# Layer norm, merged value-output projection and top-2 expert feed-forward with residual

A Trainium2 kernel in raw Bass for eight cores, and a series of changes to it. Each change is traced through the code, then its result is given.

Each core normalises 16 tiles of 128 tokens, merges the value and output weights into `wm`, adds the projection to `x` and stores the sum as `base`. The vector engine picks two experts per token and builds index tables; indirect DMAs then gather the tokens, sorted by expert, into 39 tiles. Eight passes apply the first expert weights, bias and Gelu and store the result in `hT`; eight more apply the second weights, and the vector engine accumulates masked results in `yt`, which are scattered to `z` and combined with `base`. SBUF regions are reused by hand: `b1s` lies over `wv` and `wm`, `vr` and `bx` over the weight ring, and `yt` over `xt`, `b1s` and the staging area. All order between the five queues comes from explicit semaphores.

## The inputs

The reference program's inputs, by name, type and shape, before any split over the cores:

~~~text
L0_attn_x: float32 [8, 2048, 1024]
L0_attn_w_in: float32 [3072, 1024]
L0_attn_b_in: float32 [3072]
L0_attn_w_out: float32 [1024, 1024]
L0_attn_b_out: float32 [1024]
L0_ffn_router_w: float32 [8, 1024]
L0_ffn_w1: float32 [8, 4096, 1024]
L0_ffn_b1: float32 [8, 4096]
L0_ffn_w2: float32 [8, 1024, 4096]
L0_ffn_b2: float32 [8, 1024]
~~~

## The kernel

This version passes the check below.

~~~python
import numpy as np
import concourse.bass as bass
import concourse.mybir as mybir
from concourse.bass_utils import run_bass_kernel_spmd
F32 = mybir.dt.float32
BF16 = mybir.dt.bfloat16
I32 = mybir.dt.int32
U32 = mybir.dt.uint32
AF = mybir.ActivationFunctionType
ALU = mybir.AluOpType
AX = mybir.AxisListType.X
T = 2048
D = 1024
NH = 16
E = 8
F = 4096
NTT = 16
NR = 32
NT = 39
NP = 8
RING = 9
PIECE = 1024
GT = 3
NG = NT // GT
GH = 4
NGH = (NT + GH - 1) // GH
NHL = 3
EPS = 1e-5
NXB = 15
MERGES = (0, 0, 0, 0, 0, 0, 0, 0, 0, 0, 1, 2, 1, 2, 1, 2)
ROUND = 1.5 * 2.0 ** 23
RANK_END = (16, 33, NT, NT, NT, NT, NT, NT)
def build_nc():
    nc = bass.Bass("TRN2", target_bir_lowering=False)
    def ext(name, shape, kind="ExternalInput", dtype=F32):
        return nc.dram_tensor(name, shape, dtype, kind=kind).ap()
    d_x = ext("x", [T, D])
    d_wv = ext("wv", [D, D])
    d_wo = ext("wo", [D, D])
    d_bo = ext("bo", [1, D])
    d_b2 = ext("b2", [E, D])
    d_w1 = ext("w1p", [E, NP, 4, 128, PIECE])
    d_w2 = ext("w2p", [E, NP, 4, 128, PIECE])
    d_b1 = ext("b1p", [8, E * 512])
    d_iden = ext("iden", [128, 128])
    d_misc = ext("misc", [128, 200])
    d_cst = ext("cst", [128, 193])
    d_out = ext("out", [T, D], "ExternalOutput")
    d_xn = ext("xn", [T, D], "Internal", BF16)
    d_h = ext("hT", [8, 128, NT * 512], "Internal", BF16)
    d_z = ext("z", [2 * T, D], "Internal")
    d_base = ext("base", [T, D], "Internal")
    lo = 16512
    o_ring = lo
    o_xt = o_ring + RING * 8192
    o_b1 = o_xt + NT * 2048
    o_stg = o_b1 + 2 * 16384
    o_small = o_stg + 18432
    def at(name, cols, dtype, offset):
        return nc.alloc_sbuf_tensor_at(name, [128, cols], dtype, offset=offset).ap()
    xt = at("xt", NT * 1024, BF16, o_xt)
    yt = at("yt", NR * 1024, F32, o_xt)
    o_wr = [o_ring + i * RING * 2048 for i in range(4)]
    wr = [at("wr%d" % i, RING * 1024, BF16, o_wr[i]) for i in range(4)]
    b1s = [at("b1s%d" % i, E * 512, F32, o_b1 + i * 16384) for i in range(2)]
    hb = [at("hb%d" % i, 512, F32, o_stg + i * 2048) for i in range(3)]
    hg = [at("hg%d" % i, 512, BF16, o_stg + 6144 + i * 1024) for i in range(3)]
    hts = [at("hts%d" % i, GT * 512, BF16, o_stg + 9216 + i * 3072) for i in range(3)]
    def o_bx(c, a):
        return o_wr[c] + (0 if c % 2 and a == 3 else (1 + c % 2 + 2 * a) * 2048)
    bx = [at("bx%d" % i, 1024, F32, o_bx(*divmod(i, 4))) for i in range(NTT)]
    xb = [at("xb%d" % i, 1024, F32, o_xt + 7 * 2048 + i * 4096) for i in range(NTT)]
    xnb = [at("xnb%d" % i, 1024, BF16, o_xt + i * 2048) for i in range(7)]
    xnb += [at("xnb%d" % (7 + i), 1024, BF16, o_wr[i // 2] + i % 2 * 2048) for i in range(8)]
    xnF_all = at("xnF", 4 * RING * 1024, BF16, o_ring).rearrange("p (a n) -> p a n", a=4)
    wv = at("wv_sb", 8 * 1024, BF16, o_b1)
    wm = at("wm_sb", 8 * 1024, BF16, o_b1 + 16384)
    wo = at("wo_sb", 8 * 1024, BF16, o_stg)
    brow = at("brow", 1024, BF16, o_stg + 16384)
    wmap = at("wmap", T, BF16, o_stg)
    o_scr = [o + 2 * 2048 for o in o_wr]
    scr = [at("scr%d" % i, 128, F32, o_scr[0] + i * 512) for i in range(8)]
    wide = at("wide", 1024, F32, o_scr[0])
    bo = at("bo_sb", 1024, BF16, o_scr[0] + 4096)
    oh = [at("oh%d" % k, 16 * 128, BF16, o_scr[1 + k]) for k in range(2)]
    th0 = at("th0", 16 * NR, BF16, o_scr[1] + 4096)
    wmb = at("wmb", 16 * 17, BF16, o_scr[1] + 5120)
    idp = [at("idp%d" % k, 16 * (2 + k) * NR, BF16, o_scr[3] + k * 2048) for k in range(2)]
    def idp_part(k, a):
        return idp[k].rearrange("p (i a t) -> p i a t", i=16, a=2 + k)[:, :, a]
    th = [th0.rearrange("p (i t) -> p i t", i=16), idp_part(1, 2)]
    def xnF(c, t0, n):
        o = 5 * 1024 + (c % 2) * T + t0
        return xnF_all[:, c // 2, o:o + n]
    pos_small = [o_small]
    def small(name, cols, dtype):
        size = cols * (2 if dtype is BF16 else 4)
        a = at(name, cols, dtype, pos_small[0])
        pos_small[0] += (size + 31) // 32 * 32
        return a
    tab = small("tab", (NP + 1) * 40, I32)
    etab = small("etab", 40, I32)
    ytab = small("ytab", 40, I32)
    er = small("er", 8, I32)
    gate = small("gate", 32, F32)
    mask = small("mask", 40, F32)
    zidx = small("zidx", NR, I32)
    iden = small("iden", 128, BF16)
    idx = small("idx", 40, I32)
    o_h0 = pos_small[0]
    o_vr = [o + c % 2 * 2048 for c, o in enumerate(o_wr)]
    vr = [at("vr%d" % c, 8 * PIECE, BF16, o_vr[c]) for c in range(4)]
    hld = [at("hld%d" % i, GH * 512, BF16, o) for i, o in enumerate(
        (o_h0, o_wr[0] + 8 * 2048, o_wr[2] + 8 * 2048))]
    assert o_h0 + GH * 1024 <= 229344
    misc = small("misc_sb", 200, BF16)
    rout, bvc, tri = misc[:, 0:64], misc[:, 64:72], misc[:, 72:200]
    ones = small("ones", 128, BF16)
    cst = small("cst_sb", 193, F32)
    w8, io8, tix, cp = cst[:, 0:8], cst[:, 8:16], cst[:, 16:56], cst[:, 56:64]
    i128, pidx = cst[:, 64:192], cst[:, 192:193]
    Mb = small("Mb", 128, BF16)
    eps = small("eps", 1, F32)
    bst = [small("bst%d" % i, 12, F32) for i in range(3)]
    mv = [small("mv%d" % i, 2, F32) for i in range(3)]
    lv = [small("lv%d" % i, 1, F32) for i in range(3)]
    rs = [small("rs%d" % i, 1, F32) for i in range(3)]
    mx1, mx2, f1, f2, dif, exd = [small(n, 16, F32) for n in ("mx1", "mx2", "f1", "f2", "dif", "exd")]
    ne, key, rk, bt, en, fe, it, ib, fb = [
        small(n, 8, F32) for n in ("ne", "key", "rk", "bt", "en", "fe", "it", "ib", "fb")]
    G = small("G", 64, F32)
    Gt = small("Gt", 64, F32)
    rt = small("rt", 40, F32)
    xp = small("xp", 40, F32)
    tau = small("tau", 40, F32)
    tauc = small("tauc", 40, F32)
    ixq = small("ixq", 48, F32)
    erf = small("erf", 8, F32)
    zf = small("zf", NR, F32)
    posf = small("posf", 32, F32)
    posd = small("posd", 32, F32)
    posm = small("posm", 32, F32)
    assert pos_small[0] <= 229344, pos_small[0]
    ps = nc.alloc_psum_tensor("ps", [128, 4096], F32).ap()
    bank = [ps[:, i * 512:(i + 1) * 512] for i in range(8)]
    lg = bank[2][:, 0:128]
    tot = bank[2][:, 128:256]
    ixp = bank[2][:, 256:352]
    pre = bank[7][:, 0:128]
    pair = [ps[:, 5 * 512:7 * 512], ps[:, 0:1024]]
    quad = [ps[:, i * 1024:(i + 1) * 1024] for i in (3, 0, 1, 2)]
    wmp = ps[:, 0:1024].bitcast(BF16)
    sem = nc.alloc_semaphore
    s_id0 = sem("identity_landed")
    s_mi = sem("small_weights_landed")
    s_cst = sem("constants_landed")
    s_wv = sem("wv_landed")
    s_wo = sem("wo_landed")
    s_x = [sem("x%d_landed" % i) for i in range(NTT)]
    s_xst = [sem("xn%d_stored" % i) for i in range(NXB)]
    s_xs = [sem("xs%d_landed" % i) for i in range(NG)]
    s_b2 = sem("b2_landed")
    s_b1 = [sem("b1%d_landed" % i) for i in range(2)]
    s_w = [sem("w1_%d_landed" % i) for i in range(RING)]
    s_v = [sem("w2_%d_landed" % i) for i in range(8)]
    s_bs = [sem("base%d_stored" % i) for i in range(NTT)]
    s_hs = [sem("h%d_stored" % i) for i in range(3)]
    s_hl = [sem("h%d_landed" % i) for i in range(NHL)]
    s_zs = [sem("z%d_scattered" % i) for i in range(4)]
    s_zl = [sem("z%d_landed" % i) for i in range(NTT)]
    s_os = sem("out_stored")
    s_tr = sem("xn_transposed")
    s_lg = sem("logits_done")
    s_mg = sem("wm_done")
    s_wt = sem("wmap_transposed")
    s_rt = sem("counts_done")
    s_ix = sem("rows_summed")
    s_op = sem("attention_done")
    s_tx = sem("xs_transposed")
    s_mm = sem("ffn_tile_done")
    s_tp = sem("h_transposed")
    s_xf = sem("xnF_evicted")
    s_me = sem("wm_evicted")
    s_wE = sem("wmap_evicted")
    s_ip = sem("row_parts_done")
    s_ln = sem("ln_done")
    s_rs = sem("rstd_done")
    s_ex = sem("exp_done")
    s_xe = sem("xt_evicted")
    s_ge = sem("gelu_done")
    s_dv = sem("dve_step")
    s_ms = sem("memsets_done")
    s_vr = sem("var_done")
    s_xn = sem("xn_done")
    s_lc = sem("logits_copied")
    s_df = sem("top2_diff_done")
    s_M = sem("choices_done")
    s_wm = sem("bias_weights_done")
    s_er = sem("ranks_done")
    s_th = sem("tile_hot_done")
    s_oh = sem("slot_hot_done")
    s_id = sem("rows_done")
    s_tb = sem("tables_done")
    s_oe = sem("base_added")
    s_hb = sem("bias_added")
    s_hc = sem("hT_copied")
    s_yv = sem("y_cleared_by_v")
    s_ya = sem("y_added")
    s_cm = sem("combined")
    s_yz = sem("y_cleared")
    def ring_slot(i):
        return [w[:, i * PIECE:(i + 1) * PIECE] for w in wr]
    def tile_no(p, t):
        return p * NT + t
    def drop(eng, *values):
        for a in values:
            eng.free_register(eng.to_reg(a))
    def x_tile(t):
        return xt[:, t * 1024:(t + 1) * 1024]
    def y_tile(t):
        return yt[:, t * 1024:(t + 1) * 1024]
    def piece_free(q):
        p, r = divmod(q - RING, 8)
        return tile_no(p, RANK_END[r])
    with nc.Block() as blk:
        @blk.gpsimd
        def _(g):
            g.dma_start(iden, d_iden).then_inc(s_id0, 16)
            g.dma_start(misc, d_misc).then_inc(s_mi, 16)
            g.dma_start(bo[0:1, :], d_bo).then_inc(s_mi, 16)
            g.dma_start(brow[1:E + 1, :], d_b2).then_inc(s_b2, 16)
            g.dma_start(brow[E + 1:2 * E + 1, :], d_b2).then_inc(s_b2, 16)
            for c in range(4):
                g.dma_start(wv[:, c * 2048:(c + 1) * 2048].rearrange("p (c n) -> p c n", c=2),
                            d_wv[c * 256:(c + 1) * 256].rearrange("(c p) n -> p c n", p=128)
                            ).then_inc(s_wv, 16)
            for c in range(4):
                g.dma_start(wo[:, c * 2048:(c + 1) * 2048].rearrange("p (c n) -> p c n", c=2),
                            d_wo[c * 256:(c + 1) * 256].rearrange("(c p) n -> p c n", p=128)
                            ).then_inc(s_wo, 16)
            regs = [g.alloc_register("er%d" % r) for r in range(8)]
            def load(d_w, parts, landed, p, r, which=range(4)):
                e = g.snap(regs[r], min_val=0, max_val=E - 1)
                at_e = e * (NP * 4 * 128 * PIECE)
                for i in which:
                    g.dma_start(parts[i], d_w[bass.ds(e, 1), p, i].rearrange("a p n -> p (a n)")
                                ).then_inc(landed, 16)
                    k = p * 4 + i
                    if k:
                        at_i = at_e + k * 128 * PIECE
                        drop(g, at_i * 4, at_i)
                    else:
                        drop(g, at_e * 4)
                drop(g, at_e, e)
            def load_piece(q):
                load(d_w1, ring_slot(q % RING), s_w[q % RING], q // 8, q % 8)
            def load_piece2(P, r, which=range(4)):
                i = (r + 1) % 8
                load(d_w2, [a[:, i * PIECE:(i + 1) * PIECE] for a in vr], s_v[r], P, r, which)
            def gather_x(t):
                if t >= 7 and t % 2 == 1:
                    g.wait_ge(s_bs[(t - 7) // 2], 16)
                g.indirect_dma_start(
                    out=x_tile(t), out_offset=None, in_=d_xn,
                    in_offset=bass.IndirectOffsetOnAxis(ap=idx[:, t:t + 1].bitcast(U32), axis=0)
                ).then_inc(s_xs[t // GT], 16)
            g.wait_ge(s_er, 1)
            g.reg_load(regs, er[0:1, 0:8])
            g.wait_ge(s_tr, NTT)
            for b in range(NXB):
                g.wait_ge(s_xst[b], 16 * ((NTT - b + NXB - 1) // NXB))
            load_piece(0)
            load_piece(1)
            g.wait_ge(s_id, 1)
            for t in range(7):
                gather_x(t)
            g.wait_ge(s_tb, 1)
            for q in (2, 3, 4):
                load_piece(q)
                for t in range(8 * q - 9, 8 * q - 1):
                    gather_x(t)
            for t in range(31, NT):
                gather_x(t)
            for q in (5, 6, 7, 8):
                load_piece(q)
            for q in range(RING, 8 * NP):
                g.wait_ge(s_mm, piece_free(q))
                load_piece(q)
            for t in range(NT + 1):
                for r in range(8):
                    if t == (RANK_END[r - 1] if r else 0):
                        g.wait_ge(s_mm, tile_no(NP - 1, t))
                        load_piece2(0, r, (0, 2))
                    if t == RANK_END[r]:
                        g.wait_ge(s_mm, tile_no(NP - 1, t))
                        load_piece2(0, r, (1, 3))
                if t >= 2 and t % 2 == 0:
                    g.wait_ge(s_mm, tile_no(NP - 1, t))
                    g.memset(y_tile(t // 2 - 1), 0.0).then_inc(s_yz, 1)
            for P in range(1, NP):
                for r in range(8):
                    g.wait_ge(s_mm, NP * NT + tile_no(P - 1, RANK_END[r]))
                    load_piece2(P, r)
            for t in range(NR):
                g.wait_ge(s_ya, tile_no(NP - 1, min(t + 8, NT)))
                g.indirect_dma_start(
                    out=d_z, out_offset=bass.IndirectOffsetOnAxis(
                        ap=zidx[:, t:t + 1].bitcast(U32), axis=0),
                    in_=y_tile(t), in_offset=None,
                    bounds_check=2 * T - 1, oob_is_err=False).then_inc(s_zs[t // 8], 16)
        @blk.sync
        def _(sy):
            sy.dma_start(cst, d_cst).then_inc(s_cst, 16)
            def load_b1(p):
                sy.dma_start(b1s[p % 2], d_b1[p:p + 1, :].to_broadcast([128, E * 512])
                             ).then_inc(s_b1[p % 2], 16)
            def load_h(m):
                P, j = divmod(m, NGH)
                n = min(GH, NT - j * GH) * 512
                sy.dma_start(hld[m % NHL][:, 0:n], d_h[P, :, j * GH * 512:j * GH * 512 + n]
                             ).then_inc(s_hl[m % NHL], 16)
            def store_xn(i):
                sy.wait_ge(s_xn, i + 1)
                sy.dma_start(d_xn[i * 128:(i + 1) * 128, :], xnb[i % NXB]).then_inc(s_xst[i % NXB], 16)
            for i in range(NTT):
                if i == 6:
                    sy.wait_ge(s_wv, 16 * 4)
                if i == 10:
                    sy.wait_ge(s_wo, 16 * 4)
                sy.dma_start(xb[i], d_x[i * 128:(i + 1) * 128, :]).then_inc(s_x[i], 16)
            for i in range(NTT):
                store_xn(i)
            for i in range(NTT):
                sy.wait_ge(s_oe, i + 1)
                sy.dma_start(d_base[i * 128:(i + 1) * 128, :], xb[i]).then_inc(s_bs[i], 16)
                if i == 3:
                    sy.wait_ge(s_mg, 16)
                    load_b1(0)
            sy.wait_ge(s_op, NTT)
            load_b1(1)
            for p in range(8):
                for j in range(NG):
                    m = p * NG + j
                    if m == NP * NG - 1:
                        sy.wait_ge(s_mm, NP * NT)
                        for i in range(1, NHL):
                            load_h(i)
                    sy.wait_ge(s_hc, GT * (m + 1))
                    sy.dma_start(d_h[p, :, j * GT * 512:(j + 1) * GT * 512], hts[m % 3]
                                 ).then_inc(s_hs[m % 3], 16)
                    if j == 0 and 1 <= p < 7:
                        sy.wait_ge(s_hb, tile_no(p, 0))
                        load_b1(p + 1)
                    if j == 0 and p == 7:
                        for b in range(3):
                            sy.wait_ge(s_hs[b], 16 * ((NG - b + 2) // 3))
                        load_h(0)
            for m in range(NHL, NP * NGH):
                if m == (NP - 1) * NGH:
                    for b in range(3):
                        sy.wait_ge(s_hs[b], 16 * ((NP * NG - b + 2) // 3))
                P, j = divmod(m - NHL, NGH)
                sy.wait_ge(s_mm, NP * NT + tile_no(P, min(GH * (j + 1), NT)))
                load_h(m)
            for i in range(NTT):
                sy.wait_ge(s_bs[i], 16)
            def load_base(i):
                sy.dma_start(bx[i], d_base[i * 128:(i + 1) * 128, :]).then_inc(s_x[i], 16)
            for i in range(0, NTT, 4):
                load_base(i)
            sy.wait_ge(s_mm, 2 * NP * NT)
            for i in range(NTT):
                if i % 4:
                    load_base(i)
            for i in range(4):
                sy.wait_ge(s_zs[i], 16 * 8)
            for i in range(NTT):
                sy.dma_start(yt[:, i * 2048:(i + 1) * 2048].rearrange("p (k n) -> p k n", k=2),
                             d_z.rearrange("(k t) n -> t k n", k=2)[i * 128:(i + 1) * 128]
                             ).then_inc(s_zl[i], 16)
            for i in range(NTT):
                sy.wait_ge(s_cm, i + 1)
                sy.dma_start(d_out[i * 128:(i + 1) * 128, :], bx[i]).then_inc(s_os, 16)
            sy.wait_ge(s_os, 16 * NTT)
        @blk.scalar
        def _(s):
            s.wait_ge(s_ms, 1)
            s.wait_ge(s_cst, 16)
            def evict_m(g):
                dblk, j = divmod(g, 2)
                s.wait_ge(s_mg, g + 1)
                s.activation(wm[:, dblk * 1024 + j * 512:dblk * 1024 + (j + 1) * 512],
                             bank[3 + g % 2], AF.Identity).then_inc(s_me, 1)
            def rstd(tt):
                s.wait_ge(s_vr, tt + 1)
                if tt >= 3:
                    s.wait_ge(s_xn, tt - 2)
                s.activation(lv[tt % 3], mv[tt % 3][:, 1:2], AF.Ln, bias=eps).then_inc(s_ln, 1)
                s.wait_ge(s_ln, tt + 1)
                s.activation(rs[tt % 3], lv[tt % 3], AF.Exp, scale=-0.5).then_inc(s_rs, 1)
            rstd(0)
            rstd(1)
            for tt in range(NTT):
                if tt + 2 < NTT:
                    rstd(tt + 2)
                s.wait_ge(s_tr, tt + 1)
                s.activation(
                    xnF_all[:, :, 5 * 1024:9 * 1024].rearrange("p a (c t) -> p a c t", c=2)[
                        :, :, :, tt * 128:(tt + 1) * 128],
                    bank[tt % 2].bitcast(BF16).rearrange("p (a c t) -> p a c t", a=4, c=2),
                    AF.Identity).then_inc(s_xf, 1)
                for g in range(sum(MERGES[:tt]), sum(MERGES[:tt + 1])):
                    evict_m(g)
            n = sum(MERGES)
            for g in range(n, n + 4):
                evict_m(g)
            s.wait_ge(s_df, 1)
            s.activation(exd, dif, AF.Exp).then_inc(s_ex, 1)
            for g in range(n + 4, 16):
                evict_m(g)
            s.wait_ge(s_mg, 17)
            s.activation(brow[0:1, :], ps[0:1, 3 * 512:5 * 512], AF.Identity).then_inc(s_me, 1)
            s.wait_ge(s_wt, 1)
            s.activation(wmap[0:17, :], wmp[0:17, :], AF.Identity).then_inc(s_wE, 1)
            for k in range(2):
                s.wait_ge(s_th, k + 1)
                s.activation(idp_part(k, 1), th[k], AF.Identity, scale=pidx).then_inc(s_ip, 1)
            def evict_x(t):
                s.wait_ge(s_tx, t + 1)
                s.activation(x_tile(t), bank[6 + t % 2].bitcast(BF16), AF.Identity).then_inc(s_xe, 1)
            def gelu(n):
                s.wait_ge(s_hb, n + 1)
                if n >= 3:
                    s.wait_ge(s_tp, n - 2)
                s.activation(hg[n % 3], hb[n % 3], AF.Gelu).then_inc(s_ge, 1)
            evict_x(0)
            evict_x(1)
            for n in range(8 * NT):
                if n + 2 < NT:
                    evict_x(n + 2)
                gelu(n)
        @blk.vector
        def _(v):
            steps = 0
            def step(inst):
                nonlocal steps
                inst.then_inc(s_dv, 1)
                steps += 1
                v.wait_ge(s_dv, steps)
            step(v.memset(ones, 1.0))
            step(v.memset(wmb, 1.0))
            step(v.memset(ixq, 0.0))
            v.memset(eps, EPS).then_inc(s_ms, 1)
            def stats(tt):
                x, b = xb[tt], bst[tt % 3]
                v.wait_ge(s_x[tt], 16)
                v.bn_stats(b[:, 0:6], x[:, 0:512])
                step(v.bn_stats(b[:, 6:12], x[:, 512:1024]))
                v.bn_aggr(mv[tt % 3], b).then_inc(s_vr, 1)
            stats(0)
            stats(1)
            for tt in range(NTT):
                if tt + 2 < NTT:
                    stats(tt + 2)
                v.wait_ge(s_rs, tt + 1)
                if tt >= NXB:
                    v.wait_ge(s_tr, tt - NXB + 1)
                    v.wait_ge(s_xst[tt % NXB], 16 * (tt // NXB))
                v.tensor_scalar(xnb[tt % NXB], xb[tt], mv[tt % 3][:, 0:1],
                                rs[tt % 3], ALU.subtract, ALU.mult).then_inc(s_xn, 1)
            def te_view(a):
                return a.rearrange("p (t e) -> p t e", t=16)
            def over_e(a):
                return a.unsqueeze(2).to_broadcast([128, 16, 8])
            def over_t(a):
                return a.unsqueeze(1).to_broadcast([128, 16, 8])
            Lc, tm, m1, m2, L2, sA, sB, pr = scr
            v.wait_ge(s_cst, 16)
            v.wait_ge(s_lg, NTT)
            v.tensor_copy(Lc, lg).then_inc(s_lc, 1)
            v.wait_ge(s_lc, 1)
            def first_max(src, mx, f, m):
                step(v.reduce_max(mx, te_view(src), axis=AX))
                step(v.tensor_tensor(te_view(tm), te_view(src), over_e(mx), ALU.is_equal))
                step(v.tensor_tensor(te_view(tm), te_view(tm), over_t(w8), ALU.mult))
                step(v.reduce_max(f, te_view(tm), axis=AX))
                step(v.tensor_tensor(te_view(m), over_t(w8), over_e(f), ALU.is_equal))
            first_max(Lc, mx1, f1, m1)
            step(v.scalar_tensor_tensor(L2, m1, -1e30, Lc, ALU.mult, ALU.add))
            first_max(L2, mx2, f2, m2)
            v.tensor_tensor(dif, mx2, mx1, ALU.subtract).then_inc(s_df, 1)
            v.tensor_tensor(Mb, m1, m2, ALU.add).then_inc(s_M, 1)
            v.wait_ge(s_ex, 1)
            g1, g2 = gate[:, 0:16], gate[:, 16:32]
            step(v.tensor_scalar_add(dif, exd, 1.0))
            step(v.reciprocal(g1, dif))
            step(v.tensor_tensor(g2, exd, g1, ALU.mult))
            wmv = wmb.rearrange("p (i e) -> p i e", e=17)
            step(v.tensor_tensor(te_view(tm), te_view(m1), over_e(g1), ALU.mult))
            step(v.tensor_tensor(te_view(pr), te_view(m2), over_e(g2), ALU.mult))
            step(v.tensor_tensor(tm, tm, pr, ALU.add))
            step(v.tensor_copy(wmv[:, :, 1:9], te_view(tm)))
            v.tensor_tensor(wmv[:, :, 9:17], te_view(tm), wmv[:, :, 1:9], ALU.subtract).then_inc(s_wm, 1)
            tots = L2
            v.wait_ge(s_rt, 1)
            step(v.tensor_copy(tots, tot))
            src, dst = tots, sA
            for k in (1, 2, 4, 8):
                step(v.tensor_tensor(dst[:, 8 * k:128], src[:, 8 * k:128], src[:, 0:128 - 8 * k], ALU.add))
                step(v.tensor_copy(dst[:, 0:8 * k], src[:, 0:8 * k]))
                src, dst = dst, (sB if dst is sA else sA)
            cum = src
            step(v.tensor_copy(ne, cum[:, 120:128]))
            step(v.scalar_tensor_tensor(key, ne, 8.0, w8, ALU.mult, ALU.add))
            Gv = G.rearrange("p (a b) -> p a b", a=8)
            Gtv = Gt.rearrange("p (a b) -> p a b", a=8)
            step(v.tensor_tensor(Gv, key.unsqueeze(1).to_broadcast([128, 8, 8]),
                                 key.unsqueeze(2).to_broadcast([128, 8, 8]), ALU.is_gt))
            step(v.tensor_tensor(Gtv, Gv, ne.unsqueeze(1).to_broadcast([128, 8, 8]), ALU.mult))
            step(v.reduce_sum(bt, Gtv, axis=AX))
            step(v.reduce_sum(rk, Gv, axis=AX))
            Gt1 = Gt[0:1].rearrange("p (a b) -> p a b", a=8)
            step(v.tensor_tensor(Gt1, rk[0:1].unsqueeze(1).to_broadcast([1, 8, 8]),
                                 io8[0:1].unsqueeze(2).to_broadcast([1, 8, 8]), ALU.is_equal))
            step(v.tensor_tensor(Gt1, Gt1, io8[0:1].unsqueeze(1).to_broadcast([1, 8, 8]), ALU.mult))
            step(v.reduce_sum(erf[0:1], Gt1, axis=AX))
            v.tensor_copy(er[0:1], erf[0:1]).then_inc(s_er, 1)
            v.wait_ge(s_wm, 1)
            step(v.tensor_tensor(pr, cum, tots, ALU.subtract))
            step(v.tensor_tensor(pr, pr, pre, ALU.add))
            step(v.tensor_tensor(te_view(pr), te_view(pr), over_t(bt), ALU.add))
            for k, m in ((0, m1), (1, m2)):
                step(v.tensor_tensor(tm, m, pr, ALU.mult))
                step(v.reduce_sum(posf[:, k * 16:(k + 1) * 16], te_view(tm), axis=AX))
            step(v.tensor_scalar(posd, posf, 1.0 / 128, -63.5 / 128, ALU.mult, ALU.add))
            step(v.tensor_scalar(posd, posd, ROUND, ROUND, ALU.add, ALU.subtract))
            step(v.scalar_tensor_tensor(posm, posd, -128.0, posf, ALU.mult, ALU.add))
            for k in range(2):
                v.tensor_tensor(th[k],
                                posd[:, k * 16:(k + 1) * 16].unsqueeze(2).to_broadcast([128, 16, NR]),
                                tix[:, 0:NR].unsqueeze(1).to_broadcast([128, 16, NR]),
                                ALU.is_equal).then_inc(s_th, 1)
            for k in range(2):
                v.wait_ge(s_th, k + 1)
                v.tensor_tensor(idp_part(k, 0), th[k],
                                tix[:, 0:16].unsqueeze(2).to_broadcast([128, 16, NR]), ALU.mult
                                ).then_inc(s_oh, 1)
                v.tensor_tensor(oh[k].rearrange("p (i s) -> p i s", i=16),
                                posm[:, k * 16:(k + 1) * 16].unsqueeze(2).to_broadcast([128, 16, 128]),
                                i128.unsqueeze(1).to_broadcast([128, 16, 128]),
                                ALU.is_equal).then_inc(s_oh, 1)
            step(v.tensor_tensor(en, bt, ne, ALU.add))
            step(v.tensor_scalar(fe, bt, 1.0 / 128, -63.5 / 128, ALU.mult, ALU.add))
            step(v.tensor_scalar(fe, fe, ROUND, ROUND, ALU.add, ALU.subtract))
            step(v.tensor_scalar(it, en, 1.0 / 128, 63.5 / 128, ALU.mult, ALU.add))
            step(v.tensor_scalar(it, it, ROUND, ROUND, ALU.add, ALU.subtract))
            step(v.tensor_tensor(it, it, fe, ALU.subtract))
            step(v.scalar_tensor_tensor(it, ne, 0.0, it, ALU.is_gt, ALU.mult))
            step(v.tensor_tensor(Gtv, Gv, it.unsqueeze(1).to_broadcast([128, 8, 8]), ALU.mult))
            step(v.reduce_sum(ib, Gtv, axis=AX))
            step(v.tensor_tensor(it, ib, it, ALU.add))
            step(v.tensor_tensor(fb, fe, ib, ALU.subtract))
            cmp = wide[:, 0:320].rearrange("p (t e) -> p t e", t=40)
            prod = wide[:, 320:640].rearrange("p (t e) -> p t e", t=40)
            def over_pairs(a):
                return a.unsqueeze(1).to_broadcast([128, 40, 8])
            step(v.tensor_tensor(cmp, over_pairs(it), tix.unsqueeze(2).to_broadcast([128, 40, 8]), ALU.is_le))
            step(v.reduce_sum(rt, cmp, axis=AX))
            step(v.tensor_scalar_min(rt, rt, 7.0))
            step(v.tensor_tensor(cmp, over_pairs(rk), rt.unsqueeze(2).to_broadcast([128, 40, 8]),
                                 ALU.is_equal))
            step(v.tensor_tensor(prod, cmp, over_pairs(fb), ALU.mult))
            step(v.reduce_sum(tau, prod, axis=AX))
            step(v.tensor_tensor(tau, tau, tix, ALU.add))
            step(v.tensor_scalar_min(tauc, tau, NR - 1.0))
            step(v.tensor_tensor(xp, tauc, tix, ALU.subtract))
            step(v.tensor_scalar_add(xp, xp, 7.0))
            lag = wide[:, 640:960].rearrange("p (d t) -> p d t", d=8)
            step(v.tensor_tensor(lag, xp.unsqueeze(1).to_broadcast([128, 8, 40]),
                                 io8.unsqueeze(2).to_broadcast([128, 8, 40]), ALU.is_equal))
            def add_x(i):
                v.wait_ge(s_op, i + 1)
                v.tensor_tensor(xb[i], pair[i % 2], xb[i], ALU.add).then_inc(s_oe, 1)
            add_x(0)
            v.wait_ge(s_ix, 1)
            step(v.tensor_copy(zf, ixp[:, NR:2 * NR]))
            rows = ixq[:, 7:7 + NR]
            step(v.scalar_tensor_tensor(rows, ixp[:, 0:NR], 128.0, zf, ALU.mult, ALU.add))
            ahead = bass.AP(tensor=ixq.tensor, offset=ixq.offset, ap=[ixq.ap[0], (1, 8), (1, 40)])
            pick = prod.rearrange("p t e -> p (t e)").rearrange("p (d t) -> p d t", d=8)
            step(v.tensor_tensor(pick, lag, ahead, ALU.mult))
            step(v.reduce_sum(xp, pick.rearrange("p d t -> p t d"), axis=AX))
            v.tensor_copy(idx, xp).then_inc(s_id, 1)
            step(v.scalar_tensor_tensor(zidx, ixp[:, 2 * NR:3 * NR], 2048.0, rows, ALU.mult, ALU.add))
            add_x(1)
            prod1 = prod[0:1]
            step(v.tensor_tensor(prod1, cmp[0:1], io8[0:1].unsqueeze(1).to_broadcast([1, 40, 8]), ALU.mult))
            step(v.reduce_sum(xp[0:1], prod1, axis=AX))
            step(v.tensor_scalar_mul(etab[0:1], xp[0:1], 512.0))
            step(v.tensor_scalar_mul(ytab[0:1], tauc[0:1], 1024.0))
            add_x(2)
            sl = wide[0:1, 320:640]
            ov = wide[0:1, 640:960]
            step(v.tensor_tensor(sl.rearrange("p (a t) -> p a t", a=8),
                                 rt[0:1].unsqueeze(1).to_broadcast([1, 8, 40]),
                                 cp[0:1].unsqueeze(2).to_broadcast([1, 8, 40]), ALU.add))
            step(v.tensor_scalar(ov, sl, float(RING), float(RING), ALU.is_ge, ALU.mult))
            step(v.tensor_tensor(sl, sl, ov, ALU.subtract))
            step(v.tensor_scalar_mul(tab[0:1, 0:320], sl, float(PIECE)))
            step(v.tensor_scalar(xp[0:1], rt[0:1], 7.0, 8.0, ALU.is_ge, ALU.mult))
            step(v.scalar_tensor_tensor(xp[0:1], rt[0:1], 1.0, xp[0:1], ALU.add, ALU.subtract))
            step(v.tensor_scalar_mul(tab[0:1, 320:360], xp[0:1], float(PIECE)))
            first, last = xp, rt
            step(v.tensor_tensor(prod, cmp, over_pairs(en), ALU.mult))
            step(v.reduce_sum(last, prod, axis=AX))
            step(v.tensor_tensor(prod, cmp, over_pairs(bt), ALU.mult))
            step(v.reduce_sum(first, prod, axis=AX))
            step(v.tensor_scalar_mul(tau, tau, 128.0))
            step(v.tensor_scalar_add(tau, tau, pidx))
            step(v.tensor_tensor(mask, tau, first, ALU.is_ge))
            step(v.tensor_tensor(first, last, tau, ALU.is_gt))
            v.tensor_tensor(mask, mask, first, ALU.mult).then_inc(s_tb, 1)
            for i in range(3, NTT):
                add_x(i)
            regs = [v.alloc_register("ex%d" % i) for i in range(4)]
            def copy_h(n):
                m = n // GT
                v.wait_ge(s_tp, n + 1)
                if m >= 3:
                    v.wait_ge(s_hs[m % 3], 16 * (m // 3))
                v.tensor_copy(hts[m % 3][:, (n % GT) * 512:(n % GT + 1) * 512],
                              bank[4 + n % 2].bitcast(BF16)[:, 0:512]).then_inc(s_hc, 1)
            v.wait_ge(s_tb, 1)
            for p in range(8):
                v.wait_ge(s_b1[p % 2], 16 * (p // 2 + 1))
                for t in range(NT):
                    n = tile_no(p, t)
                    if t % 4 == 0:
                        v.reg_load(regs, etab[0:1, t:t + 4])
                    e = v.snap(regs[t % 4], min_val=0, max_val=(E - 1) * 512)
                    v.wait_ge(s_mm, n + 1)
                    if n >= 3:
                        v.wait_ge(s_ge, n - 2)
                    v.tensor_tensor(hb[n % 3], bank[n % 4], b1s[p % 2][:, bass.ds(e, 512)],
                                    ALU.add).then_inc(s_hb, 1)
                    drop(v, e * 4 + (o_b1 + (p % 2) * 16384), e * 4, e)
                    if n >= 2:
                        copy_h(n - 2)
            copy_h(8 * NT - 2)
            copy_h(8 * NT - 1)
            zeroed = 19
            yregs = [v.alloc_register("yt%d" % i) for i in range(4)]
            for P in range(NP):
                for t in range(NT):
                    n = tile_no(P, t)
                    if n == 0:
                        v.wait_ge(s_yz, zeroed)
                    if n == 2 + 27 - zeroed:
                        v.wait_ge(s_ge, NP * NT)
                        v.wait_ge(s_tp, NP * NT)
                    if n == 2 + 29 - zeroed:
                        for b in range(3):
                            v.wait_ge(s_hs[b], 16 * ((NP * NG - b + 2) // 3))
                    if 2 <= n < 2 + NR - zeroed:
                        v.memset(y_tile(zeroed + n - 2), 0.0).then_inc(s_yv, 1)
                        v.wait_ge(s_yv, n - 1)
                    if t % 4 == 0:
                        v.reg_load(yregs, ytab[0:1, t:t + 4])
                    o = v.snap(yregs[t % 4], min_val=0, max_val=(NR - 1) * 1024)
                    y = yt[:, bass.ds(o, 1024)]
                    v.wait_ge(s_mm, NP * NT + n + 1)
                    if n:
                        v.wait_ge(s_ya, n)
                    v.scalar_tensor_tensor(y, quad[n % 4], mask[:, t:t + 1], y, ALU.mult, ALU.add
                                           ).then_inc(s_ya, 1)
                    drop(v, o * 4 + o_xt, o * 4, o)
            for i in range(NTT):
                z = yt[:, i * 2048:(i + 1) * 2048]
                v.wait_ge(s_x[i], 32)
                v.wait_ge(s_zl[i], 16)
                step(v.scalar_tensor_tensor(bx[i], z[:, 0:1024], gate[:, i:i + 1], bx[i],
                                            ALU.mult, ALU.add))
                v.scalar_tensor_tensor(bx[i], z[:, 1024:2048], gate[:, 16 + i:17 + i], bx[i],
                                       ALU.mult, ALU.add).then_inc(s_cm, 1)
        @blk.tensor
        def _(t):
            t.wait_ge(s_id0, 16)
            def transpose_xn(tt):
                t.wait_ge(s_xn, tt + 1)
                if tt >= 2:
                    t.wait_ge(s_xf, tt - 1)
                for c in range(8):
                    i = t.transpose(bank[tt % 2].bitcast(BF16)[:, c * 128:(c + 1) * 128],
                                    xnb[tt % NXB][:, c * 128:(c + 1) * 128], iden)
                i.then_inc(s_tr, 1)
            def logits(tt):
                if tt == 0:
                    t.wait_ge(s_mi, 16 * 2)
                t.wait_ge(s_xf, tt + 1)
                for c in range(8):
                    i = t.matmul(lg[:, tt * 8:(tt + 1) * 8], xnF(c, tt * 128, 128),
                                 rout[:, c * 8:(c + 1) * 8], start=(c == 0), stop=(c == 7))
                i.then_inc(s_lg, 1)
            def merge(g):
                dblk, j = divmod(g, 2)
                if g == 0:
                    t.wait_ge(s_wv, 16 * 4)
                    t.wait_ge(s_wo, 16 * 4)
                if g >= 2:
                    t.wait_ge(s_me, g - 1)
                for c in range(8):
                    i = t.matmul(bank[3 + g % 2],
                                 wv[:, c * 1024 + dblk * 128:c * 1024 + (dblk + 1) * 128],
                                 wo[:, c * 1024 + j * 512:c * 1024 + (j + 1) * 512],
                                 start=(c == 0), stop=(c == 7))
                i.then_inc(s_mg, 1)
            def merge_bias():
                t.wait_ge(s_me, 16)
                for j in range(2):
                    for c in range(8):
                        t.matmul(bank[3 + j][0:1, :], bvc[:, c:c + 1],
                                 wo[:, c * 1024 + j * 512:c * 1024 + (j + 1) * 512],
                                 start=(c == 0), stop=False)
                    i = t.matmul(bank[3 + j][0:1, :], ones[0:1, 0:1], bo[0:1, j * 512:(j + 1) * 512],
                                 start=False, stop=True)
                i.then_inc(s_mg, 1)
            def attention(i):
                if i == 0:
                    t.wait_ge(s_me, 17)
                    t.wait_ge(s_b2, 32)
                    t.wait_ge(s_wE, 1)
                    t.wait_ge(s_xf, NTT)
                if i >= 2:
                    t.wait_ge(s_oe, i - 1)
                for j in range(2):
                    for c in range(8):
                        t.matmul(pair[i % 2][:, j * 512:(j + 1) * 512], xnF(c, i * 128, 128),
                                 wm[:, c * 1024 + j * 512:c * 1024 + (j + 1) * 512],
                                 start=(c == 0), stop=False)
                    m = t.matmul(pair[i % 2][:, j * 512:(j + 1) * 512],
                                 wmap[0:17, i * 128:(i + 1) * 128],
                                 brow[0:17, j * 512:(j + 1) * 512], start=False, stop=True)
                m.then_inc(s_op, 1)
            for tt in range(NTT):
                transpose_xn(tt)
                if tt:
                    logits(tt - 1)
                for g in range(sum(MERGES[:tt]), sum(MERGES[:tt + 1])):
                    merge(g)
            logits(NTT - 1)
            n = sum(MERGES)
            for g in range(n, n + 4):
                merge(g)
            t.wait_ge(s_M, 1)
            t.wait_ge(s_lc, 1)
            t.matmul(pre, tri, Mb, start=True, stop=True)
            t.matmul(tot, ones, Mb, start=True, stop=True).then_inc(s_rt, 1)
            for g in range(n + 4, 16):
                merge(g)
            merge_bias()
            t.wait_ge(s_wm, 1)
            for i in range(NTT):
                m = t.transpose(wmp[0:17, i * 128:(i + 1) * 128], wmb[:, i * 17:(i + 1) * 17], iden)
            m.then_inc(s_wt, 1)
            attention(0)
            attention(1)
            t.wait_ge(s_oh, 4)
            t.wait_ge(s_ip, 2)
            for k in (1, 0):
                w = (2 + k) * NR
                for i in range(16):
                    m = t.matmul(ixp[:, 0:w], oh[k][:, i * 128:(i + 1) * 128], idp[k][:, i * w:(i + 1) * w],
                                 start=(k == 1 and i == 0), stop=(k == 0 and i == 15))
            m.then_inc(s_ix, 1)
            for i in range(2, NTT):
                attention(i)
            def transpose_xs(k):
                if k % GT == 0:
                    t.wait_ge(s_xs[k // GT], 16 * GT)
                if k >= 2:
                    t.wait_ge(s_xe, k - 1)
                for c in range(8):
                    i = t.transpose(bank[6 + k % 2].bitcast(BF16)[:, c * 128:(c + 1) * 128],
                                    x_tile(k)[:, c * 128:(c + 1) * 128], iden)
                i.then_inc(s_tx, 1)
            def transpose_h(n):
                t.wait_ge(s_ge, n + 1)
                if n >= 2:
                    t.wait_ge(s_hc, n - 1)
                for k in range(4):
                    i = t.transpose(bank[4 + n % 2].bitcast(BF16)[:, k * 128:(k + 1) * 128],
                                    hg[n % 3][:, k * 128:(k + 1) * 128], iden)
                i.then_inc(s_tp, 1)
            regs = [t.alloc_register("sl%d" % i) for i in range(4)]
            def slot(p, k):
                if k % 4 == 0:
                    t.reg_load(regs, tab[0:1, p * 40 + k:p * 40 + k + 4])
                w = t.snap(regs[k % 4], min_val=0, max_val=((RING if p < NP else 8) - 1) * PIECE)
                return w, t.snap(w + 512)
            def weights_landed(p, k):
                if k % 4 == 0 and k < 32:
                    q = 8 * p + k // 4
                    t.wait_ge(s_w[q % RING], 64 * (q // RING + 1))
            t.wait_ge(s_tb, 1)
            t.wait_ge(s_oe, NTT)
            transpose_xs(0)
            transpose_xs(1)
            for p in range(8):
                for k in range(NT):
                    n = tile_no(p, k)
                    if p == 0 and k + 2 < NT:
                        transpose_xs(k + 2)
                    w = slot(p, k)
                    weights_landed(p, k)
                    if p == 0:
                        t.wait_ge(s_xe, k + 1)
                    if n >= 4:
                        t.wait_ge(s_hb, n - 3)
                    for c in range(8):
                        i = t.matmul(bank[n % 4], x_tile(k)[:, c * 128:(c + 1) * 128],
                                     wr[c // 2][:, bass.ds(w[c % 2], 512)],
                                     start=(c == 0), stop=(c == 7))
                        drop(t, w[c % 2] * 2 + o_wr[c // 2])
                    drop(t, w[0] * 2, w[1] * 2, w[1], w[0])
                    i.then_inc(s_mm, 1)
                    if n >= 2:
                        transpose_h(n - 2)
            for P in range(NP):
                for k in range(NT):
                    n = tile_no(P, k)
                    m = P * NGH + k // GH
                    w = slot(NP, k)
                    if k % 4 == 0 and k < 32:
                        t.wait_ge(s_v[k // 4], 64 * (P + 1))
                    if k % GH == 0:
                        t.wait_ge(s_hl[m % NHL], 16 * (m // NHL + 1))
                    if n in (1, 2):
                        t.wait_ge(s_hb, NP * NT - 4 + 2 * n)
                    if n == 3:
                        t.wait_ge(s_hc, NP * NT)
                    if n >= 4:
                        t.wait_ge(s_ya, n - 3)
                    for c in range(4):
                        o = (k % GH) * 512 + c * 128
                        for j in range(2):
                            i = t.matmul(quad[n % 4][:, j * 512:(j + 1) * 512], hld[m % NHL][:, o:o + 128],
                                         vr[c][:, bass.ds(w[j], 512)], start=(c == 0), stop=(c == 3))
                            drop(t, w[j] * 2 + o_vr[c])
                    drop(t, w[0] * 2, w[1] * 2, w[1], w[0])
                    i.then_inc(s_mm, 1)
                    if n < 2:
                        transpose_h(NP * NT - 2 + n)
    return nc
_CACHE = {}
def _prep(inputs):
    w_in = np.asarray(inputs["L0_attn_w_in"], np.float32)
    b_in = np.asarray(inputs["L0_attn_b_in"], np.float32)
    w_out = np.asarray(inputs["L0_attn_w_out"], np.float32)
    b_out = np.asarray(inputs["L0_attn_b_out"], np.float32)
    rw = np.asarray(inputs["L0_ffn_router_w"], np.float32)
    w1 = np.asarray(inputs["L0_ffn_w1"], np.float32)
    b1 = np.asarray(inputs["L0_ffn_b1"], np.float32)
    w2 = np.asarray(inputs["L0_ffn_w2"], np.float32)
    b2 = np.asarray(inputs["L0_ffn_b2"], np.float32)
    wv = np.ascontiguousarray(w_in.reshape(NH, 192, D)[:, 128:192, :].reshape(D, D))
    bvc = np.ascontiguousarray(b_in.reshape(NH, 192)[:, 128:192].reshape(8, 128).T)
    wo = np.ascontiguousarray(w_out.T)
    bo = np.ascontiguousarray(b_out[None, :])
    misc = np.ascontiguousarray(np.concatenate(
        [rw.reshape(E, 8, 128).transpose(2, 1, 0).reshape(128, 64), bvc,
         np.triu(np.ones((128, 128)), 1)], axis=1)).astype(np.float32)
    iden = np.eye(128, dtype=np.float32)
    w1p = np.ascontiguousarray(
        w1.reshape(E, 8, 512, 4, 2, 128).transpose(0, 1, 3, 5, 4, 2)).reshape(E, 8, 4, 128, PIECE)
    w2p = np.ascontiguousarray(w2.reshape(E, D, 8, 4, 128).transpose(0, 2, 3, 4, 1))
    b1p = np.ascontiguousarray(b1.reshape(E, 8, 512).transpose(1, 0, 2)).reshape(8, E * 512)
    row = np.concatenate([8.0 - np.arange(8), np.arange(8), np.arange(40),
                          (-np.arange(NP)) % RING, np.arange(128)])
    cst = np.concatenate([np.broadcast_to(row, (128, 192)), np.arange(128)[:, None]], axis=1).astype(np.float32)
    return dict(wv=wv, wo=wo, bo=bo, b2=b2, w1p=w1p, w2p=w2p, b1p=b1p,
                iden=iden, misc=misc, cst=cst)
def kernel(**inputs):
    x = np.ascontiguousarray(np.asarray(inputs["L0_attn_x"], np.float32))
    w = _prep(inputs)
    if "nc" not in _CACHE:
        _CACHE["nc"] = build_nc()
    nc = _CACHE["nc"]
    in_maps = [dict(x=np.ascontiguousarray(x[c]), **w) for c in range(8)]
    res = run_bass_kernel_spmd(nc, in_maps, core_ids=list(range(8)))
    return np.stack([np.asarray(res.results[c]["out"]) for c in range(8)], axis=0)
~~~

## The check

Each version is built for the chip and then run in the instruction-level simulator with its race detector on. The run must end, and the outputs must be finite and agree with the reference within bounds. A version can fail by a data race (a PSUM bank conflict among them), a semaphore race, a deadlock, NaN or inf, wrong values, a read of memory that it has not written, or a refusal by the build. The simulator fills memory that was never written with NaN and refuses most reads of bytes that still belong to an earlier tile.

## Change 1, to the kernel above

~~~diff
--- before.py
+++ after.py
@@ -201,6 +201,7 @@
     s_oh = sem("slot_hot_done")
     s_id = sem("rows_done")
     s_tb = sem("tables_done")
+    s_bb = sem("b1_spread")
     s_oe = sem("base_added")
     s_hb = sem("bias_added")
     s_hc = sem("hT_copied")
@@ -208,6 +209,7 @@
     s_ya = sem("y_added")
     s_cm = sem("combined")
     s_yz = sem("y_cleared")
+    s_bz = sem("b1_cleared")
     def ring_slot(i):
         return [w[:, i * PIECE:(i + 1) * PIECE] for w in wr]
     def tile_no(p, t):
@@ -279,10 +281,15 @@
                 load_piece(q)
                 for t in range(8 * q - 9, 8 * q - 1):
                     gather_x(t)
+                if q == 2:
+                    g.wait_ge(s_mg, 16)
+                    g.memset(b1s[0], 0.0).then_inc(s_bz, 1)
             for t in range(31, NT):
                 gather_x(t)
             for q in (5, 6, 7, 8):
                 load_piece(q)
+            g.wait_ge(s_op, NTT)
+            g.memset(b1s[1], 0.0).then_inc(s_bz, 1)
             for q in range(RING, 8 * NP):
                 g.wait_ge(s_mm, piece_free(q))
                 load_piece(q)
@@ -312,7 +319,7 @@
         def _(sy):
             sy.dma_start(cst, d_cst).then_inc(s_cst, 16)
             def load_b1(p):
-                sy.dma_start(b1s[p % 2], d_b1[p:p + 1, :].to_broadcast([128, E * 512])
+                sy.dma_start(b1s[p % 2][0:128:32, :], d_b1[p:p + 1, :].to_broadcast([4, E * 512])
                              ).then_inc(s_b1[p % 2], 16)
             def load_h(m):
                 P, j = divmod(m, NGH)
@@ -333,10 +340,10 @@
             for i in range(NTT):
                 sy.wait_ge(s_oe, i + 1)
                 sy.dma_start(d_base[i * 128:(i + 1) * 128, :], xb[i]).then_inc(s_bs[i], 16)
-                if i == 3:
-                    sy.wait_ge(s_mg, 16)
+                if i == 8:
+                    sy.wait_ge(s_bz, 1)
                     load_b1(0)
-            sy.wait_ge(s_op, NTT)
+            sy.wait_ge(s_bz, 2)
             load_b1(1)
             for p in range(8):
                 for j in range(NG):
@@ -620,8 +627,15 @@
             step(v.tensor_tensor(mask, tau, first, ALU.is_ge))
             step(v.tensor_tensor(first, last, tau, ALU.is_gt))
             v.tensor_tensor(mask, mask, first, ALU.mult).then_inc(s_tb, 1)
+            def spread_b1(p, e):
+                if e == 0:
+                    v.wait_ge(s_b1[p % 2], 16 * (p // 2 + 1))
+                row = b1s[p % 2][:, e * 512:(e + 1) * 512]
+                v.stream_shuffle(row, row, [0] * 32).then_inc(s_bb, 1)
             for i in range(3, NTT):
                 add_x(i)
+                if i >= NTT - E:
+                    spread_b1(0, i - (NTT - E))
             regs = [v.alloc_register("ex%d" % i) for i in range(4)]
             def copy_h(n):
                 m = n // GT
@@ -632,7 +646,7 @@
                               bank[4 + n % 2].bitcast(BF16)[:, 0:512]).then_inc(s_hc, 1)
             v.wait_ge(s_tb, 1)
             for p in range(8):
-                v.wait_ge(s_b1[p % 2], 16 * (p // 2 + 1))
+                v.wait_ge(s_bb, E * (p + 1))
                 for t in range(NT):
                     n = tile_no(p, t)
                     if t % 4 == 0:
@@ -646,6 +660,8 @@
                     drop(v, e * 4 + (o_b1 + (p % 2) * 16384), e * 4, e)
                     if n >= 2:
                         copy_h(n - 2)
+                    if 16 <= t < 16 + E and p + 1 < NP:
+                        spread_b1(p + 1, t - 16)
             copy_h(8 * NT - 2)
             copy_h(8 * NT - 1)
             zeroed = 19
~~~

The bias load now writes four partitions of `b1s`, the gpsimd engine clears each buffer beforehand, and `spread_b1` copies each row across its 32-partition group with `stream_shuffle`. Two things are to be checked: whether the new waits on `s_bz`, `s_b1` and `s_op` form no cycle across the queues, and whether every bias add finds its `b1s` row landed and fully spread.

The first clear follows `gather_x(7)` to `gather_x(14)`, which need `s_bs[0]` to `s_bs[3]`, and `g.wait_ge(s_mg, 16)`. Sync issues those stores before `i == 8`, and the merges precede attention. The vector engine has done `add_x(8)` before it waits on `s_b1[0]`, so sync reaches `load_b1(0)`. The second clear needs `s_op` at 16 and all base stores, which come before `sy.wait_ge(s_bz, 2)`. For `p >= 1`, `load_b1(p + 1)` needs `s_hc` at 39p + 3 and `s_hb` at 39p, reached at `t == 4`; the shuffles wait at `t == 16`. No cycle exists. The same waits put each clear after the last read of `wv` or `wm`, and `s_bz` puts each buffer's first load after its clear.

`spread_b1` first waits for `s_b1[p % 2]` at 16 * (p // 2 + 1), one load per use of that buffer. The load fills partitions 0, 32, 64 and 96; mask `[0] * 32` copies each group's first partition over the group, whose others hold zeros or older biases. Eight shuffles bring `s_bb` to 8 * (p + 1), awaited before the adds of pass p. A refill waits for 39p adds, so the buffer's previous pass has finished.

Verdict: it passes the check.

Result: the version passed the check.

## Change 2, on top of change 1

~~~diff
--- before.py
+++ after.py
@@ -646,7 +646,7 @@
                               bank[4 + n % 2].bitcast(BF16)[:, 0:512]).then_inc(s_hc, 1)
             v.wait_ge(s_tb, 1)
             for p in range(8):
-                v.wait_ge(s_bb, E * (p + 1))
+                v.wait_ge(s_b1[p % 2], 16 * (p // 2 + 1))
                 for t in range(NT):
                     n = tile_no(p, t)
                     if t % 4 == 0:
~~~

At the start of each pass the vector engine waits for the bias load on `s_b1` in place of the shuffle count on `s_bb`. Two things are to be checked: whether the last `spread_b1(0, e)` writes are complete before pass 0 reads `b1s[0]`, and whether the shuffles for later passes are complete before their bias adds and before `load_b1` refills the buffer.

`spread_b1(0, 7)` is issued after `add_x(15)`. The waits behind it are `s_tb`, raised before that loop, `s_b1[0]` at 16, already met at `e == 0`, and `s_mm` at 1. The matmul behind `s_mm` waits for `s_oe` at 16, which `add_x(15)` raises. That covers shuffles 0 to 6, which stand ahead of `add_x(15)` in the vector FIFO, but not the shuffle of row 7.

The first bias add reads `b1s[0]` at a register offset whose bound `(E - 1) * 512` includes row 7. That shuffle raises only `s_bb`, which no line awaits now. The Trainium skill's VectorE page says the drain does not make a same-engine read after write safe, so the add races with the shuffle's write.

Later passes hold. Their last shuffle stands at `t == 23`, while matmul n waits for `s_hb` at n - 3, so `s_mm` for a pass's first tile implies the adds through tile 35 of the pass before. The refill's wait for `s_hb` at 39p also lies behind the buffer's shuffles. Pass 0 has no such chain.

Verdict: it fails with a data race.

Result: the version failed with a data race.

~~~text
RaceCondition: Single-core race (core 0)
READ(b1s0_49) without proper synchronization with prior op WRITE(b1s0_49) which is DVE instruction #197, but this READ is only synchronized with DVE instructions through #196.
Prior Instruction I-5782 : DVE StreamShuffle out=[dt.float32@b1s0_49_set+3584:[[4096, 128], [1, 512]]] in=[dt.float32@b1s0_49_set+3584:[[4096, 128], [1, 512]]] mask=(0, 0, 0, 0, 0, 0, 0, 0, 0, 0, 0, 0, 0, 0, 0, 0, 0, 0, 0, 0, 0, 0, 0, 0, 0, 0, 0, 0, 0, 0, 0, 0)  update:S[b1_spread]++1
Current Instruction I-5789 : DVE TensorTensor out=[dt.float32@hb0_51_set:[[512, 128], [1, 512]]] in=[dt.float32@ps_set:[[4096, 128], [1, 512]], dt.float32@b1s0_49_set:R[DVE_tmp_5792][[4096, 128], [1, 512]]] op=AluOpType.add  update:S[bias_added]++1
~~~

## Change 3, to the kernel above

~~~diff
--- before.py
+++ after.py
@@ -201,6 +201,7 @@
     s_oh = sem("slot_hot_done")
     s_id = sem("rows_done")
     s_tb = sem("tables_done")
+    s_bb = sem("b1_spread")
     s_oe = sem("base_added")
     s_hb = sem("bias_added")
     s_hc = sem("hT_copied")
@@ -620,8 +621,15 @@
             step(v.tensor_tensor(mask, tau, first, ALU.is_ge))
             step(v.tensor_tensor(first, last, tau, ALU.is_gt))
             v.tensor_tensor(mask, mask, first, ALU.mult).then_inc(s_tb, 1)
+            def spread_b1(p, e):
+                if e == 0:
+                    v.wait_ge(s_b1[p % 2], 16 * (p // 2 + 1))
+                row = b1s[p % 2][:, e * 512:(e + 1) * 512]
+                v.stream_shuffle(row, row, [0] * 32).then_inc(s_bb, 1)
             for i in range(3, NTT):
                 add_x(i)
+                if i >= NTT - E:
+                    spread_b1(0, i - (NTT - E))
             regs = [v.alloc_register("ex%d" % i) for i in range(4)]
             def copy_h(n):
                 m = n // GT
@@ -632,7 +640,7 @@
                               bank[4 + n % 2].bitcast(BF16)[:, 0:512]).then_inc(s_hc, 1)
             v.wait_ge(s_tb, 1)
             for p in range(8):
-                v.wait_ge(s_b1[p % 2], 16 * (p // 2 + 1))
+                v.wait_ge(s_bb, E * (p + 1))
                 for t in range(NT):
                     n = tile_no(p, t)
                     if t % 4 == 0:
@@ -646,6 +654,8 @@
                     drop(v, e * 4 + (o_b1 + (p % 2) * 16384), e * 4, e)
                     if n >= 2:
                         copy_h(n - 2)
+                    if 16 <= t < 16 + E and p + 1 < NP:
+                        spread_b1(p + 1, t - 16)
             copy_h(8 * NT - 2)
             copy_h(8 * NT - 1)
             zeroed = 19
~~~

The 128-partition bias load stays, and `spread_b1` now shuffles each `b1s` row in place, with passes waiting on `s_bb`. Two things are to be checked: whether the `s_b1` waits inside `add_x`'s loop and at `t == 16` are met by loads that do not depend on later vector work, and whether the in-place `stream_shuffle` leaves each row right and ordered against its load and readers.

`load_b1(0)` is issued at `i == 3`, after `s_oe` at 4 and `s_mg` at 16. The vector engine waits for it at `e == 0`, when `add_x(8)` has already been issued. `load_b1(1)` needs `s_op` and `s_oe` at 16, both complete before pass 0. For `1 <= p < 7`, `load_b1(p + 1)` needs `s_hb` at 39p and `s_hc` at 39p + 3, and `copy_h(39p + 2)` runs at `t == 4`, twelve tiles before the wait at `t == 16`. Every wait is met by vector work that stands ahead of it.

`to_broadcast([128, E * 512])` writes all 128 partitions with the same row, so all that the shuffle reads is `b1s` data. Mask `[0] * 32` hands each partition its group's first value, equal to the one it replaces, and the in-place write leaves the row unchanged. The shuffle follows its load through `s_b1`. Eight shuffles take `s_bb` to 8 * (p + 1), awaited before pass p adds. A refill waits for 39p adds, and the buffer's shuffles stand ahead of those in the FIFO.

Verdict: it passes the check.

Result: the version passed the check.

## Change 4, on top of change 1

~~~diff
--- before.py
+++ after.py
@@ -319,7 +319,7 @@
         def _(sy):
             sy.dma_start(cst, d_cst).then_inc(s_cst, 16)
             def load_b1(p):
-                sy.dma_start(b1s[p % 2][0:128:32, :], d_b1[p:p + 1, :].to_broadcast([4, E * 512])
+                sy.dma_start(b1s[p % 2], d_b1[p:p + 1, :].to_broadcast([128, E * 512])
                              ).then_inc(s_b1[p % 2], 16)
             def load_h(m):
                 P, j = divmod(m, NGH)
~~~

The bias load again broadcasts to all 128 partitions of `b1s`, while the gpsimd clears and the `spread_b1` shuffles stay. Two things are to be checked: whether each clear of `b1s` is ordered before the wider load that covers the same bytes, and whether each `spread_b1` is ordered after that load and before the bias adds and the next refill.

The clear of `b1s[0]` raises `s_bz` to 1 and the clear of `b1s[1]` raises it to 2. Sync waits for 1 before `load_b1(0)` and for 2 before `load_b1(1)`, so each 128-partition write starts after the clear of those bytes has completed. Both counts are reached: the first clear needs `s_mg` at 16 and `s_bs[0]` to `s_bs[3]`, stores issued before `i == 8`; the second needs `s_op` at 16 and base stores that all precede `sy.wait_ge(s_bz, 2)`. No later clear touches `b1s` while biases are in use.

`spread_b1` waits at `e == 0` for `s_b1[p % 2]` at 16 * (p // 2 + 1), the full count of that buffer's loads so far. The row is then equal in all partitions, and mask `[0] * 32` keeps it so. Pass p waits for `s_bb` at 8 * (p + 1), which eight shuffles per pass supply. `load_b1(p + 1)` waits for `s_hb` at 39p, so the adds of pass p - 1 and the shuffles ahead of them are complete before the refill.

Verdict: it passes the check.

Result: the version passed the check.

## Change 5, on top of change 3

~~~diff
--- before.py
+++ after.py
@@ -313,7 +313,7 @@
         def _(sy):
             sy.dma_start(cst, d_cst).then_inc(s_cst, 16)
             def load_b1(p):
-                sy.dma_start(b1s[p % 2], d_b1[p:p + 1, :].to_broadcast([128, E * 512])
+                sy.dma_start(b1s[p % 2][0:128:32, :], d_b1[p:p + 1, :].to_broadcast([4, E * 512])
                              ).then_inc(s_b1[p % 2], 16)
             def load_h(m):
                 P, j = divmod(m, NGH)
~~~

The bias load now writes only partitions 0, 32, 64 and 96 of `b1s`, with `spread_b1` left to fill the others. Two things are to be checked: whether every partition that `stream_shuffle` reads holds bytes written as `b1s` and not as `wv` or `wm`, and whether the mask `[0] * 32` gives all 128 partitions the loaded row before the bias adds.

`wv` starts at `o_b1` with 8 * 1024 bf16 values, 16384 bytes per partition. `b1s[0]` starts at the same offset with `E * 512` fp32 values, also 16384 bytes. The load now writes `b1s[p % 2][0:128:32, :]`, which is four partitions, so in the other 124 the last writer is the gpsimd load of `wv`. No line writes them as `b1s[0]` before `spread_b1(0, 0)`, and `row = b1s[p % 2][:, e * 512:(e + 1) * 512]` names all 128 partitions as the input of `v.stream_shuffle`. That first shuffle reads bytes that still belong to `wv`, and the check refuses such a read. `b1s[1]` over `wm` has the same fault, but its first shuffle comes only at `t == 16` of pass 0.

Mask `[0] * 32` selects partitions 0, 32, 64 and 96, exactly the loaded ones, and `s_b1` and `s_bb` order load, shuffle and add. The old bytes reach no output. Only the simulator's rule is broken.

Verdict: it reads memory that it has not written, or goes out of bounds.

Result: the version read memory that it had not written, or went out of bounds.

~~~text
RuntimeError: Attempt to read data for sbuf tensor b1s0_49 (id: 12) accessed memory that's potentially conflicting with
  - wv_sb_108 (line 60, 
~~~

## Change 6, on top of change 1

~~~diff
--- before.py
+++ after.py
@@ -340,10 +340,10 @@
             for i in range(NTT):
                 sy.wait_ge(s_oe, i + 1)
                 sy.dma_start(d_base[i * 128:(i + 1) * 128, :], xb[i]).then_inc(s_bs[i], 16)
-                if i == 8:
-                    sy.wait_ge(s_bz, 1)
+                if i == 3:
+                    sy.wait_ge(s_mg, 16)
                     load_b1(0)
-            sy.wait_ge(s_bz, 2)
+            sy.wait_ge(s_op, NTT)
             load_b1(1)
             for p in range(8):
                 for j in range(NG):
~~~

The sync engine issues the first two bias loads after `s_mg` and `s_op` in place of the `s_bz` counts. Two things are to be checked: whether the gpsimd `memset` of each `b1s` buffer is ordered against the `load_b1` write into it, and whether `spread_b1` reads each buffer only after both that clear and that load.

`load_b1(0)` is issued at `i == 3`, after `s_oe` at 4 and `s_mg` at 16. `g.memset(b1s[0], 0.0)` also waits for `s_mg` at 16 and, through `gather_x(13)`, for `s_bs[3]`. No line awaits `s_bz` any more, and gpsimd never waits on `s_b1[0]`. Base store 3 is issued just before the load, but its landing says nothing of the load's. The clear can therefore run while the load is in flight. Both write partitions 0, 32, 64 and 96, so this is a race between two writes, and the clear can erase landed biases.

`spread_b1(0, 0)` waits only for `s_b1[0]` at 16, so it follows the load but not the clear. The memset may change the row during or after the shuffle. For `b1s[1]` the load and the clear both wait for `s_op` at 16 with no order between them; that second fault comes later in both queues.

Verdict: it fails with a data race.

Result: the version failed with a data race.

~~~text
RaceCondition: Single-core race (core 0)
WRITE(b1s0_49) without proper synchronization with prior op WRITE(b1s0_49) that updates b10_landed to 16, but this WRITE only waited on b10_landed >= 0. The prior op is SDMA packets on HWDGE queue of SP (qSPDynamicHW) engines 0,1,2,3 (#37 on engine 0).
Prior Instruction I-3750 :  SP DMACopy out=[dt.float32@b1s0_49_set:[[131072, 4], [1, 4096]]] in=[dt.float32@b1p_set:[[0, 4], [1, 4096]]] queue=qSPDynamicHW mode=Copy oob_is_err=True cce_op=AluOpType.bypass single_packet=False ant_dge_precooked=False  update:S[b10_landed]+=16
Current Instruction I-326 :  PL Memset out=[dt.float32@b1s0_49_set:[[4096, 128], [1, 4096]]] mode=Const constant=0  update:S[b1_cleared]++1
~~~

## Change 7, to the kernel above

~~~diff
--- before.py
+++ after.py
@@ -66,9 +66,7 @@
     hb = [at("hb%d" % i, 512, F32, o_stg + i * 2048) for i in range(3)]
     hg = [at("hg%d" % i, 512, BF16, o_stg + 6144 + i * 1024) for i in range(3)]
     hts = [at("hts%d" % i, GT * 512, BF16, o_stg + 9216 + i * 3072) for i in range(3)]
-    def o_bx(c, a):
-        return o_wr[c] + (0 if c % 2 and a == 3 else (1 + c % 2 + 2 * a) * 2048)
-    bx = [at("bx%d" % i, 1024, F32, o_bx(*divmod(i, 4))) for i in range(NTT)]
+    bx = [at("bx%d" % i, 1024, F32, o_wr[i // 4] + i // 4 % 2 * 2048 + i % 4 * 4096) for i in range(NTT)]
     xb = [at("xb%d" % i, 1024, F32, o_xt + 7 * 2048 + i * 4096) for i in range(NTT)]
     xnb = [at("xnb%d" % i, 1024, BF16, o_xt + i * 2048) for i in range(7)]
     xnb += [at("xnb%d" % (7 + i), 1024, BF16, o_wr[i // 2] + i % 2 * 2048) for i in range(8)]
~~~

The `bx` tiles move to uniform offsets in each `wr` region, starting at its base for even regions and 2048 bytes in for odd ones. Two things are to be checked: whether the `load_base` calls issued before `s_mm` reaches `2 * NP * NT` avoid `vr` pieces the last pass still reads, and whether those tiles also stay clear of `hld` buffers in use.

`load_base(0)`, `load_base(4)`, `load_base(8)` and `load_base(12)` precede `sy.wait_ge(s_mm, 2 * NP * NT)`. Their tiles now start at `o_vr[c]` and cover 4096 bytes, pieces 0 and 1 of `vr[c]`. `load_piece2` puts rank r in piece `(r + 1) % 8`, so these are ranks 7 and 0.

The last `load_h`, with m = 79, waits for `tile_no(7, 28)` tiles of the second phase, so sync knows only that tiles 0 to 27 of the last pass are done. Rank 0 ends by `RANK_END[0]`, 16, and is clear. The tensor engine waits for rank 7's last load, `s_v[7]` at 64 * 8 = 512, only at `k == 28`; its previous wait on `s_v[7]` was for 448. The write into `bx[0]` is thus unordered against the gpsimd load of `vr[0]` piece 0, and against rank 7's reads from tile 28 on. This is a race.

The `hld` buffers stay clear: even regions end at 16384, where `hld[1]` and `hld[2]` begin, and odd ones start 2048 bytes in, where those end.

Verdict: it fails with a data race.

Result: the version failed with a data race.

~~~text
RaceCondition: Single-core race (core 0)
WRITE(bx0_60) without proper synchronization with prior op WRITE(vr0_138) that updates w2_7_landed to 464, but this WRITE only waited on w2_7_landed >= 448. Both are SDMA packets (numbered per (queue, engine) ring, over the whole run, in the order their producers registered them): prior is packets on SWDGE queue 0 (qPoolDynamic) engines 0,1,2,3,4,5,6,7,8,9,10,11,12,13,14,15 (#560 on engine 0); current is packets on HWDGE queue of SP (qSPDynamicHW) engines 0,1,2,3,4,5,6,7,8,9,10,11,12,13,14,15 (#241 on engine 0): different DMA queues, and nothing but a waited semaphore orders packets across que [cut]
[cut]
~~~
